# A change to a kernel

A Trainium2 kernel in raw Bass for eight cores. Each change is traced through the code before it is run; then its result is given, and at the end why.

## The inputs

From the reference program:

~~~python
kernel_name = 'mk_recurrent_d1_jaxref_1024_9c03bb'
def setup_inputs(seed: int = 0):
    np.random.seed(seed)
    _w = jnp.asarray
    def _L0_attn_setup():
        import jax, jax.numpy as jnp
        import numpy as np
        EMBED_DIM = 1024
        NUM_HEADS = 16
        HEAD_DIM = EMBED_DIM // NUM_HEADS
        BATCH = 2
        SEQ = 2048
        key = jax.random.key(seed)
        ks = jax.random.split(key, 9)
        f16 = jnp.float16
        def w(k):
            return (jax.random.normal(k, (EMBED_DIM, EMBED_DIM), dtype=jnp.float32) * 0.02).astype(f16)
        def b(k):
            return (jax.random.normal(k, (EMBED_DIM,), dtype=jnp.float32) * 0.02).astype(f16)
        hidden = (jax.random.normal(ks[0], (BATCH, SEQ, EMBED_DIM), dtype=jnp.float32) * 0.5).astype(f16)
        return {'hidden_states': hidden, 'wq': w(ks[1]), 'bq': b(ks[2]), 'wk': w(ks[3]), 'bk': b(ks[4]), 'wv': w(ks[5]), 'bv': b(ks[6]), 'wo': w(ks[7]), 'bo': b(ks[8])}
    _L0_attn_in = _L0_attn_setup()
    def _L0_ffn_setup():
        import jax, jax.numpy as jnp
        import numpy as np
        R = 64
        key = jax.random.key(seed)
        k1, k2, k3 = jax.random.split(key, 3)
        B, S, D_IN, D_OUT = (8, 4096, 1024, 1024)
        x = jax.random.normal(k1, (B, S, D_IN), dtype=jnp.float32)
        weight = jax.random.normal(k2, (D_OUT, D_IN), dtype=jnp.float32) * (1.0 / np.sqrt(D_IN))
        disha = jax.random.normal(k3, (R, D_OUT), dtype=jnp.float32) * 0.01
        return {'x': x, 'weight': weight, 'disha': disha}
    _L0_ffn_in = _L0_ffn_setup()
    _d = {
        "L0_attn_hidden_states": _L0_attn_in["hidden_states"],
        "L0_attn_wq": _L0_attn_in["wq"],
        "L0_attn_bq": _L0_attn_in["bq"],
        "L0_attn_wk": _L0_attn_in["wk"],
        "L0_attn_bk": _L0_attn_in["bk"],
        "L0_attn_wv": _L0_attn_in["wv"],
        "L0_attn_bv": _L0_attn_in["bv"],
        "L0_attn_wo": _L0_attn_in["wo"],
        "L0_attn_bo": _L0_attn_in["bo"],
        "L0_ffn_weight": _L0_ffn_in["weight"],
        "L0_ffn_disha": _L0_ffn_in["disha"],
    }
    _x0 = _d["L0_attn_hidden_states"]
    _d["L0_attn_hidden_states"] = jax.random.normal(jax.random.fold_in(jax.random.key(seed), 1), (8, 2048, 1024), dtype=_x0.dtype)
    del _x0
    return _d
~~~

## The kernel

This version passes the check below. Lines that stand in the diff are not repeated here, as marked.

~~~python
import numpy as np
import concourse.bass as bass
import concourse.mybir as mybir
from concourse.bass_utils import run_bass_kernel_spmd
from contextlib import ExitStack
F32 = mybir.dt.float32
F16 = mybir.dt.float16
AF = mybir.ActivationFunctionType
ALU = mybir.AluOpType
T, E, H, D = 2048, 1024, 16, 64
NP = 128
NTT = T // NP
# ... lines 13 to 19 stand in the diff
    out, u = [], 0
    for tc in range(NTC):
        for p in range(NPAIR):
            for sc in range(0, 4 * tc + 4, 2):
                out.append((tc, p, [(u + i, sc + i, max(0, sc + i - 4 * tc) * NP) for i in range(2)]))
                u += 2
# ... lines 26 to 58 stand in the diff
        return n
    def evict(n):
        kind = tiles[n][0]
        order.append(("EV", n) + tiles[n])
# ... lines 63 to 79 stand in the diff
        else:
            order.append(("MM", n, 0, ECH))
            advance(ECH * MM_US)
        evict(n)
    def ln(tt):
        order.append(("LNS", tt))
        later(2.5, "LNR", tt)
# ... lines 87 to 94 stand in the diff
    for tt in range(4):
        n = tile("T", tt)
        order.append(("T", n, tt))
        evict(n)
        if tt < 2:
            order += [("LNS", tt + 2), ("LNR", tt + 2)]
        if tt < 3:
            order.append(("LNA", tt + 1))
        for h in range(2):
# ... lines 104 to 110 stand in the diff
    def fill(q, count):
        done = 0
        while done < count and (q or cur[0] is not None):
            if cur[0] is None:
                w = q.pop(0)
# ... lines 116 to 127 stand in the diff
            advance((b - a) * MM_US)
            done += b - a
            cur[1] = b
            if b == ECH:
                evict(n)
                cur[0] = None
        return done
    lag = []
    def values(b):
        tc, p, units = bs[b]
        order.append(("PV", b))
# ... lines 139 to 154 stand in the diff
            if units[0][1] == 0:
                while p > 0 and any(w[0] in "KQ" and w[1:] == (tc, p) for w in q):
# ... lines 157 to 193 stand in the diff
    for i, n in enumerate(last):
        if i >= 6:
# ... lines 196 to 209 stand in the diff
    bqk_d = nc.dram_tensor("bqk", [NP, 2 * ECH], F16, kind="ExternalInput").ap()
    bv_d = nc.dram_tensor("bv", [1, E], F16, kind="ExternalInput").ap()
    bo_d = nc.dram_tensor("bo", [1, E], F16, kind="ExternalInput").ap()
    tri_d = nc.dram_tensor("tri", [NP, NP], F16, kind="ExternalInput").ap()
    eye_d = nc.dram_tensor("eye", [NP, NP], F16, kind="ExternalInput").ap()
    out_d = nc.dram_tensor("out", [T, E], F32, kind="ExternalOutput").ap()
    base = (nc.sbuf_base + 31) // 32 * 32
    top = nc.sbuf_top
    used = 0
    def at(name, shape, dtype, off=None):
        nonlocal used
        per = int(np.prod(shape[1:])) * mybir.dt.size(dtype)
        if off is None:
            off = used
            used += (per + 31) // 32 * 32
# ... lines 225 to 245 stand in the diff
    tmp = at("tmp", [NP, 512], F32, o_xn)
    tri = at("tri_sb", [NP, NP], F16)
    eye = at("eye_sb", [NP, NP], F16)
    o_bvo = used
    bvb = at("bvb", [NP, E], F16)
    bob = at("bob", [NP, E], F16, o_bvo)
    st6 = [at(f"st6_{i}", [NP, 12], F32) for i in range(2)]
    mv = [at(f"mv_{i}", [NP, 2], F32) for i in range(2)]
    lnv = [at(f"lnv_{i}", [NP, 1], F32) for i in range(2)]
    rstd = [at(f"rstd_{i}", [NP, 1], F32) for i in range(2)]
    neg2 = at("neg2", [NP, 1], F32)
# ... lines 257 to 266 stand in the diff
    masks = list(np.cumsum([1 if sc >= 4 * tc else 0 for _, tc, _, sc, _ in UNITS]))
    nth, seen = [], {}
    for t in TILES:
        nth.append(seen.get(t[0], 0))
        seen[t[0]] = nth[-1] + 1
    o_nth = {t[1:]: nth[n] for n, t in enumerate(TILES) if t[0] == "O"}
    tile_no = {t: n for n, t in enumerate(TILES)}
    def bank_of(n):
        k = n - (len(TILES) - 8)
        if k < 0 or k >= 6:
            return n % 2
        return (n % 2) if k < 2 else 2 + (k - 2)
    with ExitStack() as ctx:
        e = ctx.enter_context
        PSS = e(nc.psum_tensor("PSS", [NP, 4, 512], F32))
        PSO = e(nc.psum_tensor("PSO", [NP, 2, 512], F32))
        PSF = e(nc.psum_tensor("PSF", [NP, 2, 512], F32))
        sem = lambda n: e(nc.semaphore(n))
        s_eye, s_tri, s_bqk16, s_bv, s_bo, s_d2 = (sem(n) for n in ("s_eye", "s_tri", "s_bqk16", "s_bv", "s_bo", "s_d2"))
        s_wv = [sem(f"s_wv{i}") for i in range(2)]
        s_wo = sem("s_wo")
        s_wqk = [sem(f"s_wqk{i}") for i in range(3)]
        s_wt = [sem(f"s_wt{i}") for i in range(2)]
        s_xf = [sem(f"s_xf{i}") for i in range(4)]
# ... lines 291 to 326 stand in the diff
                if t[0] == "WQK":
                    c = t[1]
                    if c >= 3:
                        sp.wait_ge(s_tile, tile_no["Q", (c - 3) // 8, (c - 3) % 8] + 1)
                    sp.dma_start(out=wqk[c % 3][:], in_=wqk_d[c % 8].rearrange(
                        "p (a e o) -> p a e o", a=2, e=ECH)).then_inc(s_wqk[c % 3], 16)
                elif t[0] == "XL" and t[1] >= 4:
                    tt = t[1]
# ... lines 335 to 388 stand in the diff
            def bank_free(n):
                if n >= 2 and bank_of(n) < 2:
                    before = n - 2 if n < len(TILES) - 2 else n - 6
                    pe.wait_ge(s_ev[TILES[before][0]], nth[before] + 1)
            for t in ORDER:
                if t[0] == "T":
                    _, n, tt = t
                    pe.wait_ge(s_xn, tt + 1)
                    bank_free(n)
                    for j in range(ECH):
                        ins = pe.transpose(psT[n % 2][:, j * NP:(j + 1) * NP], xn[:, j * NP:(j + 1) * NP], eye[:])
                    ins.then_inc(s_tile, 1)
                elif t[0] == "MM":
                    _, n, a, b = t
                    kind, i, j = TILES[n]
                    if a == 0:
                        bank_free(n)
                        if kind == "V":
                            pe.wait_ge(s_ev["T"], i + 1)
                            pe.wait_ge(s_wv[j], 16)
                        elif kind in "KQ":
# ... lines 410 to 416 stand in the diff
                            if bank_of(n) >= 2:
                                pe.wait_ge(s_exp, len(UNITS))
                    elif kind == "O" and i >= 12:
# ... lines 420 to 426 stand in the diff
                            l, r = wqk[(8 * i + j) % 3][:, 1, ec, :], keys(i, ec)
                        elif kind == "G":
                            l, r = XG[:, i + 1, ec, :], Weff[:, ec, j * 512:(j + 1) * 512]
                        else:
                            l, r = QA[i // 4][:, ec, i % 4 * NP:(i % 4 + 1) * NP], wo[:, ec, j * 512:(j + 1) * 512]
                        ins = pe.matmul(ps(n), l, r, start=ec == 0, stop=ec == ECH - 1)
                    if b == ECH:
                        ins.then_inc(s_tile, 1)
                elif t[0] == "S":
                    tc, p, units = BS[t[1]]
                    if units[0][1] == 0:
                        pe.wait_ge(s_ev["K"], 8 * tc + p + 1)
                        pe.wait_ge(s_ev["Q"], 8 * tc + p + 1)
                    for i, (u, sc, off) in enumerate(units):
                        if u >= 2:
                            pe.wait_ge(s_exp, u - 1)
                        for h in range(2):
                            ins = pe.matmul(PSS[:, 2 * i + h, off:512],
                                            KT[64 * h:64 * h + 64, p, sc * NP:(sc + 1) * NP],
                                            QA[tc][64 * h:64 * h + 64, p, off:512], start=True, stop=True)
                        ins.then_inc(s_s, 1)
                elif t[0] == "PV":
                    tc, p, units = BS[t[1]]
                    for u, sc, off in units:
                        if sc >= 4 * tc:
                            pe.wait_ge(s_mask, int(masks[u]))
# ... lines 453 to 468 stand in the diff
                    if tt < 4:
                        x = xfirst[tt]
                        dve.wait_ge(s_xf[tt], 16)
                    else:
                        x = xin[tt % 2]
                        dve.wait_ge(s_x[tt % 2], 16 * (tt // 2 - 1))
                    if tt >= 2:
                        dve.wait_ge(s_mv, tt - 1)
                    dve.bn_stats(st6[tt % 2][:, 0:6], x[:, 0:512]).then_inc(s_st, 1)
                    dve.bn_stats(st6[tt % 2][:, 6:12], x[:, 512:1024]).then_inc(s_st, 1)
                    dve.wait_ge(s_st, 2 * tt + 2)
                    if tt >= 2:
                        dve.wait_ge(s_xn, tt - 1)
                    dve.bn_aggr(mv[tt % 2][:], st6[tt % 2][:]).then_inc(s_mv, 1)
                elif t[0] == "LNA":
                    tt = t[1]
                    dve.wait_ge(s_rstd, tt + 1)
                    if tt >= 1:
                        dve.wait_ge(s_tile, tile_no["T", tt - 1] + 1)
                    x = xfirst[tt] if tt < 4 else xin[tt % 2]
# ... lines 489 to 499 stand in the diff
                elif t[0] == "EV" and t[2] == "V":
# ... lines 501 to 510 stand in the diff
                elif t[0] == "EV" and t[2] in "KQ":
                    _, n, kind, tc, p = t
                    if kind == "K" and tc + p == 0:
                        dve.wait_ge(s_bqk16, 16)
                        dve.tensor_copy(bqk[:], bqk16[:]).then_inc(s_cst, 1)
                        dve.wait_ge(s_cst, 1)
                    dve.wait_ge(s_tile, n + 1)
                    if kind == "K":
                        dve.tensor_scalar(KT[:, p, tc * 512:(tc + 1) * 512], ps(n), bqk[:, p:p + 1], None,
# ... lines 520 to 560 stand in the diff
            act.preload_act_table_set(EXP_SET)
            act.wait_ge(s_cst0, 1)
            for t in ORDER:
                if t[0] == "LNR":
                    tt = t[1]
                    act.wait_ge(s_mv, tt + 1)
                    if tt >= 2:
                        act.wait_ge(s_xn, tt - 1)
                    act.activation(lnv[tt % 2][:], mv[tt % 2][:, 1:2], AF.Ln, bias=epsc[:]).then_inc(s_ln, 1)
                    act.wait_ge(s_ln, tt + 1)
                    act.activation(rstd[tt % 2][:], lnv[tt % 2][:], AF.Exp, scale=-0.5).then_inc(s_rstd, 1)
                elif t[0] == "SILU":
                    act.preload_act_table(AF.Silu)
                elif t[0] == "EXP":
                    act.preload_act_table_set(EXP_SET)
                elif t[0] == "EV" and t[2] == "G":
                    _, n, _, tt, h = t
# ... lines 578 to 595 stand in the diff
                    tc, p, units = BS[t[1]]
                    for u, sc, off in units:
                        if sc >= 4 * tc:
                            pool.wait_ge(s_exp, u + 1)
                            a = PT[u % 6][:, :, off:off + NP]
                            pool.tensor_tensor(a, a, tri2, ALU.mult).then_inc(s_mask, 1)
# ... lines 602 to 619 stand in the diff
    x = np.asarray(inputs["L0_attn_hidden_states"])
    wq = np.asarray(inputs["L0_attn_wq"])
    wk = np.asarray(inputs["L0_attn_wk"])
    wv = np.asarray(inputs["L0_attn_wv"])
    wo = np.asarray(inputs["L0_attn_wo"])
    bq = np.asarray(inputs["L0_attn_bq"])
    bk = np.asarray(inputs["L0_attn_bk"])
    bv = np.asarray(inputs["L0_attn_bv"])
    bo = np.asarray(inputs["L0_attn_bo"])
    w = np.asarray(inputs["L0_ffn_weight"])
    disha = np.asarray(inputs["L0_ffn_disha"])
    def by_pair(a):
        return a.reshape(NPAIR, NP, ECH, NP).transpose(0, 3, 2, 1)
    def by_row(a):
# ... lines 634 to 640 stand in the diff
        bv=np.ascontiguousarray(bv.reshape(1, E)),
        bo=np.ascontiguousarray(bo.reshape(1, E)),
        tri=np.triu(np.ones((NP, NP), dtype=f16)),
        eye=np.eye(NP, dtype=f16),
    )
    return [dict(x=np.ascontiguousarray(x[b]), **common) for b in range(8)]
def kernel(**inputs):
    in_maps = make_inputs(inputs)
    nc = build_program()
    res = run_bass_kernel_spmd(nc, in_maps, core_ids=list(range(8)))
    return np.stack([res.results[b]["out"] for b in range(8)], axis=0)
~~~

## The check

Each version is built for the chip and then run in the instruction-level simulator with its race detector on. The run must end, and the outputs must be finite and agree with the reference within bounds. A version can fail by a data race, a semaphore race, a deadlock, NaN or inf, wrong values, a read of memory that it has not written, or a refusal by the build. The simulator fills memory that was never written with NaN and refuses most reads of bytes that still belong to an earlier tile.

## Change 1, to the kernel above

~~~diff
--- before.py
+++ after.py
@@ -13,7 +13,6 @@
 ECH = E // NP
 NTC = 4
 NPAIR = H // 2
-VW = 130
 MM_US = 0.2155
 EXP_SET = "natural_log_exp_and_others"
 def batches():
@@ -26,33 +25,48 @@
     return out
 def fillers(tc):
     q = []
-    if tc < 3:
-        n = 4 * (tc + 1)
-        for p in range(1, NPAIR):
-            q += [("K", tc, p), ("Q", tc, p)]
+    n = 4 * (tc + 1)
+    for p in range(1, NPAIR):
+        q += [("K", tc, p), ("Q", tc, p)]
+        if tc < 3:
             if 2 <= p <= 5:
                 q.append(("T", n + p - 2))
             if p <= 4:
                 q.append(("LN", n + p - 1))
+        if tc == 0 and p >= 4:
+            q += [("WEFF", 2 * p - 8), ("WEFF", 2 * p - 7)]
+        if tc == 1 and p <= 4:
+            q += [("WEFF", 2 * p + 6), ("WEFF", 2 * p + 7)]
+        if (tc, p) in GATES:
+            q.append(("GB",) + GATES[tc, p])
+    if tc < 3:
         q += [("V", tt, h) for tt in range(n, n + 4) for h in range(2)]
         q += [("K", tc + 1, 0), ("Q", tc + 1, 0)]
+        if (tc, 8) in GATES:
+            q.append(("GB",) + GATES[tc, 8])
     else:
-        for p in range(1, NPAIR):
-            q += [("K", tc, p), ("Q", tc, p)]
+        q += [("GB", 14, 15), ("WO",), ("GAP", 40)]
         q += [("O", tt, h) for tt in range(12) for h in range(2)]
     return q
-GATES = {(1, 4): 0, (2, 4): 1, (3, 3): 2, (3, 6): 3}
+GATES = {(1, 5): (0, 1), (1, 8): (2, 3), (2, 2): (4, 5), (2, 5): (6, 7), (2, 8): (8, 9), (3, 3): (10, 11),
+         (3, 7): (12, 13)}
+WEIGHT = {"T": 2, "LN": 0, "WEFF": 0, "WO": 0, "GB": 4 * ECH}
+BOUNDARY = 16
+def weight(w):
+    return w[1] if w[0] == "GAP" else WEIGHT.get(w[0], ECH)
 def schedule():
     order, due, tiles = [], [], []
     now = [0.0]
     bs = batches()
     def later(us, *token):
         due.append((now[0] + us, len(due), token))
+    burst = [False]
     def advance(us):
         now[0] += us
         for d in sorted(x for x in due if x[0] <= now[0]):
-            due.remove(d)
-            order.append(d[2])
+            if not (burst[0] and d[2][0] in ("LNR", "LNA", "XL")):
+                due.remove(d)
+                order.append(d[2])
     def tile(kind, *which):
         n = len(tiles)
         tiles.append((kind,) + which)
@@ -63,17 +77,16 @@
         if kind == "Q" and tiles[n][1] * 8 + tiles[n][2] + 3 < 32:
             order.append(("WQK", tiles[n][1] * 8 + tiles[n][2] + 3))
         if kind == "V" and tiles[n][1:] == (NTT - 1, 1):
-            order.append(("WO",))
+            order.append(("BO",))
         if kind == "O":
-            later(2.0, "ST", tiles[n][1], tiles[n][2])
-    def start(n):
-        if tiles[n][0] == "O":
-            if tiles[n][2] == 0:
-                order.append(("XR", tiles[n][1]))
-            order.append(("XB", tiles[n][1], tiles[n][2]))
+            tt, h = tiles[n][1:]
+            later(2.5, "ST", tt, h)
+            if h == 1 and tt + 2 < 12:
+                later(2.5, "XR", tt + 2)
+            if (tt, h) == (3, 1):
+                order.append(("XF",))
     def whole(kind, *which):
         n = tile(kind, *which)
-        start(n)
         if kind == "T":
             order.append(("T", n) + which)
             advance(0.6)
@@ -87,8 +100,6 @@
         later(4.0, "LNA", tt)
         if tt + 2 < NTT:
             later(5.5, "XL", tt + 2)
-    for tt in range(4):
-        order.append(("XL", tt))
     for c in range(3):
         order.append(("WQK", c))
     order += [("LNS", 0), ("LNR", 0), ("LNS", 1), ("LNR", 1), ("LNA", 0)]
@@ -104,7 +115,7 @@
             whole("V", tt, h)
     for tt in (4, 5):
         order.append(("XL", tt))
-    order.append(("WEFF",))
+    order += [("WL", 0), ("WL", 1)]
     whole("K", 0, 0)
     whole("Q", 0, 0)
     cur = [None, 0]
@@ -116,12 +127,32 @@
                 if w[0] == "LN":
                     ln(w[1])
                     continue
+                if w[0] == "WEFF":
+                    order.append(w)
+                    if w[1] + 2 < 2 * ECH:
+                        order.append(("WL", w[1] + 2))
+                    continue
+                if w[0] == "WO":
+                    order.append(w)
+                    continue
+                if w[0] == "GAP":
+                    done += w[1]
+                    continue
                 if w[0] == "T":
                     whole(*w)
                     done += 2
                     continue
+                if w[0] == "GB":
+                    order.append(("SILU",))
+                    burst[0] = True
+                    for tt in w[1:]:
+                        for h in range(2):
+                            whole("G", tt, h)
+                    burst[0] = False
+                    order.append(("EXP",))
+                    done += 4 * ECH
+                    continue
                 cur[0], cur[1] = tile(*w), 0
-                start(cur[0])
             n, a = cur
             b = min(ECH, a + count - done)
             order.append(("MM", n, a, b))
@@ -139,16 +170,19 @@
         advance(sum(2 * (512 - off) for _, _, off in units) / 2400)
         if units[1][1] == 4 * tc + 3:
             k = tc * 8 + p
-            order.append(("OST", k))
+            order.append(("LNK", k))
             if k < 31:
-                later(5.0, "RCP", k)
-                later(8.0, "BC", k)
-                later(11.0, "NRM", k)
+                later(2.2, "NRM", k)
+            return True
+        return False
+    xb = [(tt, h) for tt in range(12, 16) for h in range(2)]
     for tc in range(NTC):
         q = fillers(tc)
-        total = sum({"T": 2, "LN": 0}.get(w[0], ECH) for w in q)
-        weight = sum(1024 - u[0][2] - u[1][2] for c, _, u in bs if c == tc)
+        total = sum(weight(w) for w in q)
+        columns = sum(1024 - u[0][2] - u[1][2] for c, _, u in bs if c == tc)
         seen = emitted = 0
+        if tc == 3:
+            order += [("XR", 0), ("XR", 1)]
         for b, (c, p, units) in enumerate(bs):
             if c != tc:
                 continue
@@ -157,37 +191,24 @@
                     emitted += fill(q, ECH)
                 if cur[0] is not None and tiles[cur[0]][0] in "KQ":
                     emitted += fill(q, ECH - cur[1])
-                if (tc, p) in GATES:
-                    if cur[0] is not None:
-                        emitted += fill(q, ECH - cur[1])
-                    g = GATES[tc, p]
-                    order.append(("SILU",))
-                    for tt in range(4 * g, 4 * g + 4):
-                        for h in range(2):
-                            whole("G", tt, h)
-                    order.append(("EXP",))
-            order.append(("S", b))
+            order += [("S", b), ("E", b, 0)]
             n = sum(512 - off for _, _, off in units)
             advance(n / 2400 + 0.2)
             lag.append(b)
-            if len(lag) > 2:
-                values(lag.pop(0))
+            end = len(lag) > 2 and values(lag.pop(0))
+            order.append(("E", b, 1))
+            if tc == 3 and p >= 6 and units[0][1] % 4 == 2 and xb:
+                order.append(("XB",) + xb.pop(0))
             seen += n
-            want = total * seen // weight - emitted
+            want = max(total * seen // columns - emitted, BOUNDARY if end else 0)
             if want > 0:
                 emitted += fill(q, want)
         emitted += fill(q, 10000)
     while lag:
         values(lag.pop(0))
     last = [tile("O", tt, h) for tt in range(12, 16) for h in range(2)]
-    order.append(("RCP", 31))
-    order.append(("BC", 31))
-    for n in last[:3]:
-        start(n)
     for n in last[:6]:
         order.append(("MM", n, 0, ECH - 1))
-        advance(7 * MM_US)
-    advance(100.0)
     order.append(("NRM", 31))
     for n in last[:6]:
         order.append(("MM", n, ECH - 1, ECH))
@@ -196,14 +217,14 @@
             order.append(("MM", n, 0, ECH))
         order.append(("EV", n) + tiles[n])
         order.append(("ST",) + tiles[n][1:])
-        if i + 3 < 8:
-            start(last[i + 3])
+    advance(100.0)
+    assert not due and not xb
     return order, tiles
 def build_program():
     nc = bass.Bass("TRN2", target_bir_lowering=False)
     x_d = nc.dram_tensor("x", [T, E], F16, kind="ExternalInput").ap()
     wqk_d = nc.dram_tensor("wqk", [NPAIR, NP, 2 * ECH * NP], F16, kind="ExternalInput").ap()
-    wv_d = nc.dram_tensor("wv", [NP, ECH, E], F16, kind="ExternalInput").ap()
+    wv_d = nc.dram_tensor("wv", [2, NP, ECH, 512], F16, kind="ExternalInput").ap()
     wo_d = nc.dram_tensor("wo", [NP, ECH, E], F16, kind="ExternalInput").ap()
     wT_d = nc.dram_tensor("wT", [E, E], F32, kind="ExternalInput").ap()
     disha_d = nc.dram_tensor("disha", [64, E], F32, kind="ExternalInput").ap()
@@ -225,21 +246,22 @@
         assert base + off + per <= top, (name, off, per, top - base)
         return nc.alloc_sbuf_tensor_at(name, shape, dtype, offset=base + off)
     KT = at("KT", [NP, ECH, T], F16)
-    Vp = at("Vp", [NP, NTT, NPAIR, VW], F16)
+    Vp = at("Vp", [NP, NTT, NPAIR, 192], F16)
     XG = at("XG", [NP, NTT + 1, ECH, NP], F16)
     o_QA = used
-    QA = [at(f"QA{i}", [NP, ECH, 512], F16) for i in range(NTC)]
+    QA = [at(f"QA{i}", [NP, ECH, 512], F16) for i in range(NTC - 1)]
+    o_weff = used
     Weff = at("Weff", [NP, ECH, E], F16)
-    o_wvo = used
-    wv = at("wv_sb", [NP, ECH, E], F16)
-    wo = at("wo_sb", [NP, ECH, E], F16, o_wvo)
+    o_wv = used
+    wv = at("wv_sb", [NP, 2, ECH, 512], F16)
+    wo = at("wo_sb", [NP, ECH, E], F16, o_weff)
+    QA.append(at("QA3", [NP, ECH, 512], F16, o_wv))
+    esb = [at(f"esb{i}", [NP, 512], F32, o_wv + 8192 + 2048 * i) for i in range(4)]
+    o_wqk = used
     wqk = [at(f"wqk{i}", [NP, 2, ECH, NP], F16) for i in range(3)]
     o_PT = used
     PT = [at(f"PT{i}", [NP, 2, 512], F16) for i in range(6)]
-    stage = [at(f"stage{i}", [NP, 2, 512], F16) for i in range(2)]
-    Rb = [at(f"Rb{i}", [NP, 512], F16) for i in range(2)]
-    o_esb = used
-    esb = [at(f"esb{i}", [NP, 512], F32) for i in range(3)]
+    Rb = [at(f"Rb{i}", [NP, 512], F32) for i in range(2)]
     xin = [at(f"xin{i}", [NP, E], F16) for i in range(2)]
     o_xn = used
     xn = at("xn", [NP, E], F16)
@@ -257,10 +279,13 @@
     epsc = at("epsc", [NP, 1], F32)
     bqk16 = at("bqk16", [NP, 2 * ECH], F16)
     bqk = at("bqk", [NP, 2 * ECH], F32)
-    lsp = [at(f"lsp{i}", [NP, 8], F16) for i in range(2)]
     xfirst = [at(f"xfirst{i}", [NP, E], F16, o_PT + 2048 * i) for i in range(4)]
-    wbuf = [at(f"wbuf{i}", [NP, E], F32, o_QA + 2 * 8192 + 4096 * i) for i in range(2)]
-    D2 = at("D2", [NP, E], F32, o_esb)
+    wbuf = [at(f"wbuf{i}", [NP, 512], F32, o_QA + 2 * 8192 + 2048 * i) for i in range(2)]
+    D2 = at("D2", [NP, E], F32, o_QA + 2 * 8192 + 4096)
+    xlast = [at(f"xlast{i}", [NP, E], F16, o_QA + 2048 * i) for i in range(4)]
+    elast = [at(f"elast{i}", [NP, 512], F32, o_wqk + 2048 * i if i < 6 else o_QA + 8192 + 2048 * (i - 6))
+             for i in range(8)]
+    tlast = [at(f"tlast{i}", [NP, 512], F32, o_PT + 2048 * i) for i in range(6)]
     ORDER, TILES = schedule()
     BS = batches()
     UNITS = [(u, tc, p, sc, off) for tc, p, units in BS for u, sc, off in units]
@@ -291,36 +316,34 @@
         s_x = [sem(f"s_x{i}") for i in range(2)]
         s_ones, s_cst, s_cst0, s_weff = sem("s_ones"), sem("s_cst"), sem("s_cst0"), sem("s_weff")
         s_st, s_mv, s_ln, s_rstd, s_xn = (sem(n) for n in ("s_st", "s_mv", "s_ln", "s_rstd", "s_xn"))
+        s_xl = sem("s_xl")
         s_tile = sem("s_tile")
         s_ev = {k: sem(f"s_ev{k}") for k in "TVKQGO"}
         s_s, s_exp, s_mask, s_pv = sem("s_s"), sem("s_exp"), sem("s_mask"), sem("s_pv")
-        s_ost, s_rcp, s_nrm = sem("s_ost"), sem("s_rcp"), sem("s_nrm")
-        s_lrow = [sem(f"s_lrow{i}") for i in range(2)]
-        s_rrow = [sem(f"s_rrow{i}") for i in range(2)]
-        s_rb = [sem(f"s_rb{i}") for i in range(2)]
-        s_bog, s_xb, s_add = sem("s_bog"), sem("s_xb"), sem("s_add")
-        s_out = [sem(f"s_out{i}") for i in range(3)]
+        s_lnl, s_rb, s_nrm = sem("s_lnl"), sem("s_rb"), sem("s_nrm")
+        s_mul, s_add, s_addp, s_bog, s_xb = (sem(n) for n in ("s_mul", "s_add", "s_addp", "s_bog", "s_xb"))
+        s_out = [sem(f"s_out{i}") for i in range(4)]
+        s_outlast = sem("s_outlast")
         block = e(nc.Block())
         def ps(n):
             b = bank_of(n)
             return PSF[:, b, :] if b < 2 else PSS[:, b - 2, :]
         psT = [PSF.ap().bitcast(F16)[:, i, :] for i in range(2)]
         tri2 = bass.AP(tri.ap().tensor, tri.ap().offset, [list(tri.ap().ap[0]), [0, 2], [1, NP]])
-        vones = Vp[:, :, :, 64:66].rearrange("p t q c -> p (t q) c")
-        def spread(row):
-            return bass.AP(row.tensor, row.offset, [list(row.ap[0]), [0, 64], [1, 512]])
+        def out_buffer(m):
+            return esb[m % 4] if m < 24 else elast[m - 24]
         def keys(tc, ec):
             return XG[:, 4 * tc + 1:4 * tc + 5, ec, :]
         @block.sync
         def sync_program(sp):
             sp.dma_start(out=xfirst[0][:], in_=x_d[0:NP, :]).then_inc(s_xf[0], 16)
             sp.dma_start(out=eye[:], in_=eye_d).then_inc(s_eye, 16)
-            for tt in range(1, 4):
+            for tt in range(1, 3):
                 sp.dma_start(out=xfirst[tt][:], in_=x_d[tt * NP:(tt + 1) * NP, :]).then_inc(s_xf[tt], 16)
-            for h in range(2):
-                sp.dma_start(out=wv[:, :, h * 512:(h + 1) * 512],
-                             in_=wv_d[:, :, h * 512:(h + 1) * 512]).then_inc(s_wv[h], 16)
+            sp.dma_start(out=wv[:, 0], in_=wv_d[0]).then_inc(s_wv[0], 16)
+            sp.dma_start(out=xfirst[3][:], in_=x_d[3 * NP:4 * NP, :]).then_inc(s_xf[3], 16)
             sp.dma_start(out=bvb[:], in_=bv_d.to_broadcast([NP, E])).then_inc(s_bv, 16)
+            sp.dma_start(out=wv[:, 1], in_=wv_d[1]).then_inc(s_wv[1], 16)
             sp.dma_start(out=bqk16[:], in_=bqk_d).then_inc(s_bqk16, 16)
             sp.dma_start(out=tri[:], in_=tri_d).then_inc(s_tri, 16)
             for t in ORDER:
@@ -335,54 +358,44 @@
                     if tt >= 6:
                         sp.wait_ge(s_xn, tt - 1)
                     sp.dma_start(out=xin[tt % 2][:], in_=x_d[tt * NP:(tt + 1) * NP, :]).then_inc(s_x[tt % 2], 16)
-                elif t[0] == "WEFF":
-                    sp.dma_start(out=D2[0:64, :], in_=disha_d).then_inc(s_d2, 16)
-                    sp.dma_start(out=D2[64:128, :], in_=disha_d).then_inc(s_d2, 16)
-                    for ec in range(ECH):
-                        if ec >= 2:
-                            sp.wait_ge(s_weff, ec - 1)
-                        sp.dma_start(out=wbuf[ec % 2][:], in_=wT_d[ec * NP:(ec + 1) * NP, :]).then_inc(s_wt[ec % 2], 16)
-                elif t[0] == "WO":
-                    sp.wait_ge(s_tile, tile_no["V", NTT - 1, 1] + 1)
-                    sp.dma_start(out=wo[:], in_=wo_d).then_inc(s_wo, 16)
+                elif t[0] == "WL":
+                    i, ec, h = t[1], t[1] // 2, t[1] % 2
+                    if i == 0:
+                        sp.dma_start(out=D2[0:64, :], in_=disha_d).then_inc(s_d2, 16)
+                        sp.dma_start(out=D2[64:128, :], in_=disha_d).then_inc(s_d2, 16)
+                    if i >= 2:
+                        sp.wait_ge(s_weff, i - 1)
+                    sp.dma_start(out=wbuf[h][:], in_=wT_d[ec * NP:(ec + 1) * NP, h * 512:(h + 1) * 512]).then_inc(
+                        s_wt[h], 16)
+                elif t[0] == "BO":
                     sp.wait_ge(s_ev["V"], 2 * NTT)
                     sp.dma_start(out=bob[:], in_=bo_d.to_broadcast([NP, E])).then_inc(s_bo, 16)
-                elif t[0] == "OST":
-                    k = t[1]
-                    sp.wait_ge(s_ost, k + 1)
-                    sp.dma_start(out=lsp[k % 2][0:64, :], in_=stage[k % 2][64:65, 0, :].rearrange(
-                        "o (a b) -> o a b", b=8)).then_inc(s_lrow[k % 2], 16)
-                    sp.dma_start(out=lsp[k % 2][64:128, :], in_=stage[k % 2][63:64, 1, :].rearrange(
-                        "o (a b) -> o a b", b=8)).then_inc(s_lrow[k % 2], 16)
-                elif t[0] == "RCP":
-                    k = t[1]
-                    sp.wait_ge(s_rcp, k + 1)
-                    for h in range(2):
-                        sp.dma_start(out=stage[k % 2][96 + h:97 + h, 0, :].rearrange("o (a b) -> o a b", b=8),
-                                     in_=lsp[k % 2][64 * h:64 * h + 64, :]).then_inc(s_rrow[k % 2], 16)
-                elif t[0] == "BC":
-                    k = t[1]
-                    sp.wait_ge(s_rrow[k % 2], 32 * (k // 2 + 1))
-                    if k >= 2:
-                        sp.wait_ge(s_nrm, k - 1)
-                    for h in range(2):
-                        sp.dma_start(out=Rb[k % 2][64 * h:64 * h + 64, :],
-                                     in_=spread(stage[k % 2][96 + h:97 + h, 0, :])).then_inc(s_rb[k % 2], 16)
+                elif t[0] == "WO":
+                    sp.wait_ge(s_tile, tile_no["G", NTT - 1, 1] + 1)
+                    sp.dma_start(out=wo[:], in_=wo_d).then_inc(s_wo, 16)
                 elif t[0] == "XR":
                     tt = t[1]
-                    if tt >= 2:
-                        sp.wait_ge(s_xb, o_nth[tt - 2, 1] + 1)
+                    if tt < 2:
+                        sp.wait_ge(s_xn, 15 + tt)
                     else:
-                        sp.wait_ge(s_xn, NTT)
+                        sp.wait_ge(s_add, 2 * tt - 2)
                     sp.dma_start(out=xin[tt % 2][:], in_=x_d[tt * NP:(tt + 1) * NP, :]).then_inc(s_x[tt % 2], 16)
+                elif t[0] == "XF":
+                    sp.wait_ge(s_tile, tile_no["O", 3, 1] + 1)
+                    for i in range(4):
+                        sp.dma_start(out=xlast[i][:], in_=x_d[(12 + i) * NP:(13 + i) * NP, :]).then_inc(s_xl, 16)
                 elif t[0] == "ST":
                     _, tt, h = t
                     m = o_nth[tt, h]
-                    sp.wait_ge(s_add, m + 1)
+                    if m >= 24 and m % 2 == 0:
+                        sp.wait_ge(s_addp, (m - 24) // 2 + 1)
+                    else:
+                        sp.wait_ge(s_add, m + 1 if m < 24 else 24 + (m - 24) // 2 + 1)
                     sp.dma_start(out=out_d[tt * NP:(tt + 1) * NP, h * 512:(h + 1) * 512],
-                                 in_=esb[m % 3][:]).then_inc(s_out[m % 3], 16)
-            for i in range(3):
-                sp.wait_ge(s_out[i], 16 * len(range(i, 32, 3)))
+                                 in_=out_buffer(m)[:]).then_inc(s_out[m % 4] if m < 24 else s_outlast, 16)
+            for i in range(4):
+                sp.wait_ge(s_out[i], 16 * len(range(i, 24, 4)))
+            sp.wait_ge(s_outlast, 16 * 8)
         @block.tensor
         def tensor_program(pe):
             pe.wait_ge(s_eye, 16)
@@ -410,7 +423,7 @@
                             pe.wait_ge(s_ev["T"], 4 * i + 4)
                             pe.wait_ge(s_wqk[(8 * i + j) % 3], 16 * ((8 * i + j) // 3 + 1))
                         elif kind == "G":
-                            pe.wait_ge(s_weff, ECH)
+                            pe.wait_ge(s_weff, 2 * ECH)
                         else:
                             pe.wait_ge(s_nrm, 8 * (i // 4) + 8 - (b < ECH and i >= 12))
                             pe.wait_ge(s_wo, 16)
@@ -420,7 +433,7 @@
                         pe.wait_ge(s_nrm, 32)
                     for ec in range(a, b):
                         if kind == "V":
-                            l, r = XG[:, i + 1, ec, :], wv[:, ec, j * 512:(j + 1) * 512]
+                            l, r = XG[:, i + 1, ec, :], wv[:, j, ec, :]
                         elif kind == "K":
                             l, r = wqk[(8 * i + j) % 3][:, 0, ec, :], keys(i, ec)
                         elif kind == "Q":
@@ -453,16 +466,17 @@
                         else:
                             pe.wait_ge(s_exp, u + 1)
                         if sc == 0 and u > 0:
-                            pe.wait_ge(s_ost, 8 * tc + p)
+                            pe.wait_ge(s_nrm, 8 * tc + p)
                         pe.wait_ge(s_ev["V"], 2 * sc + p // 4 + 1)
+                        if u == 0:
+                            pe.wait_ge(s_ones, 1)
                         first, last = sc == 0, sc == 4 * tc + 3
                         pe.matmul(PSO[:, 0, off:512], Vp[:, sc, p, 0:128], PT[u % 6][:, 0, off:512],
                                   start=first, stop=last)
-                        pe.matmul(PSO[:, 1, off:512], Vp[:, sc, p, 2:130], PT[u % 6][:, 1, off:512],
+                        pe.matmul(PSO[:, 1, off:512], Vp[:, sc, p, 64:192], PT[u % 6][:, 1, off:512],
                                   start=first, stop=last).then_inc(s_pv, 1)
         @block.vector
         def vector_program(dve):
-            dve.memset(vones, 1.0).then_inc(s_ones, 1)
             for t in ORDER:
                 if t[0] == "LNS":
                     tt = t[1]
@@ -489,11 +503,13 @@
                     dve.tensor_scalar(xn[:], x[:], mv[tt % 2][:, 0:1], rstd[tt % 2][:],
                                       ALU.subtract, ALU.mult).then_inc(s_xn, 1)
                 elif t[0] == "WEFF":
-                    dve.wait_ge(s_d2, 32)
-                    for ec in range(ECH):
-                        dve.wait_ge(s_wt[ec % 2], 16 * (ec // 2 + 1))
-                        dve.tensor_add(Weff[:, ec, :], wbuf[ec % 2][:], D2[:]).then_inc(s_weff, 1)
-                elif t[0] == "EV" and t[2] == "T":
+                    ec, h = t[1] // 2, t[1] % 2
+                    c = slice(h * 512, (h + 1) * 512)
+                    if t[1] == 0:
+                        dve.wait_ge(s_d2, 32)
+                    dve.wait_ge(s_wt[h], 16 * (ec + 1))
+                    dve.tensor_add(Weff[:, ec, c], wbuf[h][:], D2[:, c]).then_inc(s_weff, 1)
+                elif t[0] == "EV" and t[2] == "T" and t[3] >= 4:
                     _, n, _, tt = t
                     dve.wait_ge(s_tile, n + 1)
                     dve.tensor_copy(XG[:, tt + 1, :, :].rearrange("p a b -> p (a b)"), psT[n % 2]).then_inc(s_ev["T"], 1)
@@ -501,10 +517,9 @@
                     _, n, _, tt, h = t
                     if tt + h == 0:
                         dve.wait_ge(s_bv, 16)
-                        dve.wait_ge(s_ones, 1)
                     dve.wait_ge(s_tile, n + 1)
                     v = Vp[:, tt, 4 * h:4 * h + 4, :]
-                    v = bass.AP(v.tensor, v.offset, [list(v.ap[0]), [VW, 4], [66, 2], [1, 64]])
+                    v = bass.AP(v.tensor, v.offset, [list(v.ap[0]), [192, 4], [128, 2], [1, 64]])
                     dve.tensor_tensor(v, ps(n).rearrange("p (a b c) -> p a b c", a=4, b=2),
                                       bvb[:, h * 512:(h + 1) * 512].rearrange("p (a b c) -> p a b c", a=4, b=2),
                                       ALU.add).then_inc(s_ev["V"], 1)
@@ -520,41 +535,45 @@
                                           ALU.add).then_inc(s_ev["K"], 1)
                     else:
                         if tc == 2 and p == 0:
-                            dve.wait_ge(s_weff, ECH)
+                            dve.wait_ge(s_weff, 2 * ECH)
                         dve.tensor_scalar(QA[tc][:, p, :], ps(n), bqk[:, 8 + p:9 + p], None,
                                           ALU.add).then_inc(s_ev["Q"], 1)
                 elif t[0] == "EV" and t[2] == "O":
                     _, n, _, tt, h = t
                     m = nth[n]
+                    c = slice(h * 512, (h + 1) * 512)
+                    g = XG[:, tt, 4 * h:4 * h + 4, :].rearrange("p a b -> p (a b)")
                     dve.wait_ge(s_tile, n + 1)
-                    if m >= 1:
-                        dve.wait_ge(s_add, m)
                     dve.wait_ge(s_ev["G"], 2 * tt + h + 1)
-                    g = XG[:, tt, 4 * h:4 * h + 4, :].rearrange("p a b -> p (a b)")
-                    dve.tensor_tensor(tmp[:], ps(n), g, ALU.mult).then_inc(s_ev["O"], 1)
-                    dve.wait_ge(s_xb, m + 1)
-                    dve.wait_ge(s_ev["O"], m + 1)
-                    dve.tensor_tensor(esb[m % 3][:], esb[m % 3][:], tmp[:], ALU.add).then_inc(s_add, 1)
-                elif t[0] == "OST":
-                    k = t[1]
-                    tc, p = k // 8, k % 8
-                    dve.wait_ge(s_pv, sum(8 * (4 * c + 4) for c in range(tc)) + (p + 1) * (4 * tc + 4))
-                    if k >= 2:
-                        dve.wait_ge(s_nrm, k - 1)
-                    dve.tensor_copy(stage[k % 2][0:66, 0, :], PSO[0:66, 0, :])
-                    dve.tensor_copy(stage[k % 2][:, 1, :], PSO[:, 1, :]).then_inc(s_ost, 1)
-                elif t[0] == "RCP":
-                    k = t[1]
-                    dve.wait_ge(s_lrow[k % 2], 32 * (k // 2 + 1))
-                    with nc.allow_low_precision(reason="1/l in f16"):
-                        dve.reciprocal(lsp[k % 2][:], lsp[k % 2][:]).then_inc(s_rcp, 1)
+                    if m < 24:
+                        if m == 0:
+                            dve.wait_ge(s_bo, 16)
+                        else:
+                            dve.wait_ge(s_add, m)
+                        dve.tensor_tensor(tmp[:], ps(n), bob[:, c], ALU.add).then_inc(s_ev["O"], 1)
+                        dve.wait_ge(s_ev["O"], m + 1)
+                        dve.tensor_tensor(tmp[:], tmp[:], g, ALU.mult).then_inc(s_mul, 1)
+                        dve.wait_ge(s_mul, m + 1)
+                        dve.wait_ge(s_x[tt % 2], 16 * (6 + tt // 2 + 1))
+                        if m >= 4:
+                            dve.wait_ge(s_out[m % 4], 16 * (m // 4))
+                        dve.tensor_tensor(esb[m % 4][:], tmp[:], xin[tt % 2][:, c], ALU.add).then_inc(s_add, 1)
+                    else:
+                        if m == 30:
+                            dve.wait_ge(s_addp, 1)
+                            dve.wait_ge(s_add, 25)
+                        t_m = tlast[(m - 24) % 6]
+                        dve.tensor_tensor(t_m[:], ps(n), g, ALU.mult).then_inc(s_ev["O"], 1)
+                        if m % 2 == 1:
+                            dve.wait_ge(s_ev["O"], m + 1)
+                            dve.wait_ge(s_xb, m - 23)
+                            dve.tensor_tensor(out_buffer(m)[:], out_buffer(m)[:], t_m[:], ALU.add).then_inc(s_add, 1)
                 elif t[0] == "NRM":
                     k = t[1]
                     tc, p = k // 8, k % 8
-                    dve.wait_ge(s_rb[k % 2], 32 * (k // 2 + 1))
-                    dve.wait_ge(s_ost, k + 1)
-                    dve.tensor_tensor(QA[tc][0:64, p, :], stage[k % 2][0:64, 0, :], Rb[k % 2][0:64, :], ALU.mult)
-                    dve.tensor_tensor(QA[tc][64:128, p, :], stage[k % 2][64:128, 1, :], Rb[k % 2][64:128, :],
+                    dve.wait_ge(s_rb, k + 1)
+                    dve.tensor_tensor(QA[tc][0:64, p, :], PSO[0:64, 0, :], Rb[k % 2][0:64, :], ALU.mult)
+                    dve.tensor_tensor(QA[tc][64:128, p, :], PSO[64:128, 1, :], Rb[k % 2][64:128, :],
                                       ALU.mult).then_inc(s_nrm, 1)
         @block.scalar
         def scalar_program(act):
@@ -578,18 +597,35 @@
                     act.wait_ge(s_tile, n + 1)
                     g = XG[:, tt, 4 * h:4 * h + 4, :].rearrange("p a b -> p (a b)")
                     act.activation(g, ps(n), AF.Silu).then_inc(s_ev["G"], 1)
-                elif t[0] == "S":
+                elif t[0] == "EV" and t[2] == "T" and t[3] < 4:
+                    _, n, _, tt = t
+                    act.wait_ge(s_tile, n + 1)
+                    act.activation(XG[:, tt + 1, :, :].rearrange("p a b -> p (a b)"), psT[n % 2],
+                                   AF.Copy).then_inc(s_ev["T"], 1)
+                elif t[0] == "E":
                     tc, p, units = BS[t[1]]
-                    for i, (u, sc, off) in enumerate(units):
-                        act.wait_ge(s_s, u + 1)
-                        if u >= 6:
-                            act.wait_ge(s_pv, u - 5)
-                        act.activation(PT[u % 6][:, :, off:512], PSS[:, 2 * i:2 * i + 2, off:512],
-                                       AF.Exp, bias=neg2[:], scale=0.125).then_inc(s_exp, 1)
+                    u, sc, off = units[t[2]]
+                    act.wait_ge(s_s, u + 1)
+                    if u >= 6:
+                        act.wait_ge(s_pv, u - 5)
+                    act.activation(PT[u % 6][:, :, off:512], PSS[:, 2 * t[2]:2 * t[2] + 2, off:512],
+                                   AF.Exp, bias=neg2[:], scale=0.125).then_inc(s_exp, 1)
+                elif t[0] == "LNK":
+                    k = t[1]
+                    tc, p = k // 8, k % 8
+                    act.wait_ge(s_pv, sum(8 * (4 * c + 4) for c in range(tc)) + (p + 1) * (4 * tc + 4))
+                    if k >= 2:
+                        act.wait_ge(s_nrm, k - 1)
+                    R = Rb[k % 2]
+                    act.activation(R[0:64, :], PSO[64:128, 0, :], AF.Ln)
+                    act.activation(R[64:128, :], PSO[0:64, 1, :], AF.Ln).then_inc(s_lnl, 1)
+                    act.wait_ge(s_lnl, k + 1)
+                    act.activation(R[:], R[:], AF.Exp, scale=-1.0).then_inc(s_rb, 1)
         @block.gpsimd
         def gpsimd_program(pool):
             pool.memset(neg2[:], -2.0)
             pool.memset(epsc[:], 1e-5).then_inc(s_cst0, 1)
+            pool.memset(Vp[:, :, :, 64:128].rearrange("p t q c -> p (t q) c"), 1.0).then_inc(s_ones, 1)
             pool.wait_ge(s_tri, 16)
             for t in ORDER:
                 if t[0] == "S":
@@ -602,18 +638,26 @@
                 elif t[0] == "XB":
                     _, tt, h = t
                     m = o_nth[tt, h]
-                    if m == 0:
+                    c = slice(h * 512, (h + 1) * 512)
+                    if m == 24:
                         pool.wait_ge(s_bo, 16)
-                        pool.wait_ge(s_weff, ECH)
-                    if m >= 3:
-                        pool.wait_ge(s_out[m % 3], 16 * (m // 3))
+                        pool.wait_ge(s_xl, 64)
+                        pool.wait_ge(s_tile, tile_no["Q", 3, 7] + 1)
+                    if m == 30:
+                        pool.wait_ge(s_tile, tile_no["O", 7, 1] + 1)
                     pool.wait_ge(s_ev["G"], 2 * tt + h + 1)
                     g = XG[:, tt, 4 * h:4 * h + 4, :].rearrange("p a b -> p (a b)")
-                    pool.tensor_tensor(esb[m % 3][:], bob[:, h * 512:(h + 1) * 512], g, ALU.mult).then_inc(s_bog, 1)
-                    pool.wait_ge(s_bog, m + 1)
-                    pool.wait_ge(s_x[tt % 2], 16 * (6 + tt // 2 + 1))
-                    pool.tensor_tensor(esb[m % 3][:], esb[m % 3][:], xin[tt % 2][:, h * 512:(h + 1) * 512],
+                    pool.tensor_tensor(out_buffer(m)[:], bob[:, c], g, ALU.mult).then_inc(s_bog, 1)
+                    pool.wait_ge(s_bog, m - 23)
+                    pool.tensor_tensor(out_buffer(m)[:], out_buffer(m)[:], xlast[tt - 12][:, c],
                                        ALU.add).then_inc(s_xb, 1)
+                elif t[0] == "EV" and t[2] == "O":
+                    _, n, _, tt, h = t
+                    m = nth[n]
+                    if m >= 24 and m % 2 == 0:
+                        pool.wait_ge(s_ev["O"], m + 1)
+                        pool.tensor_tensor(out_buffer(m)[:], out_buffer(m)[:], tlast[(m - 24) % 6][:],
+                                           ALU.add).then_inc(s_addp, 1)
     return nc
 def make_inputs(inputs):
     f16 = np.float16
@@ -634,7 +678,7 @@
         return np.ascontiguousarray(a.reshape(E, ECH, NP).transpose(2, 1, 0))
     common = dict(
         wqk=np.ascontiguousarray(np.stack([by_pair(wk), by_pair(wq)], axis=2)).reshape(NPAIR, NP, 2 * ECH * NP),
-        wv=by_row(wv), wo=by_row(wo),
+        wv=np.ascontiguousarray(by_row(wv).reshape(NP, ECH, 2, 512).transpose(2, 0, 1, 3)), wo=by_row(wo),
         wT=np.ascontiguousarray(w.T.astype(np.float32)),
         disha=np.ascontiguousarray(disha.astype(np.float32)),
         bqk=np.ascontiguousarray(np.concatenate([bk.reshape(ECH, NP).T, bq.reshape(ECH, NP).T], axis=1)),
~~~

### Trace

1. Hunks in order.
- Constants: `VW` goes. `fillers` gains WEFF, GB, WO and GAP items; `GATES` is remapped; `BOUNDARY = 16`; `advance` holds LNR/LNA/XL during a burst.
- Scheduler: ST/XR/XF/BO tokens, `("E", b, i)`, `("LNK", k)`, NRM after 2.2, XB in tc 3.
- SBUF: Vp rows are 192 wide; QA3 and `esb` lie over `wv`; `wo` lies over Weff; `wbuf`/D2 over QA2; `xlast` over QA0; `elast` over wqk and QA1; `tlast` over PT.
- Semaphores: s_lnl, s_rb, s_mul, s_addp, s_xl, s_outlast, four s_out.
- SP, PE, DVE, ACT and Pool follow; T evictions 0..3 move to ACT; the ones memset moves to Pool; `wv` is repacked on the host.

2. Space. Vp grows by 16*8*62*2 = 15872 bytes. Removed: QA3 8192, stage 4096, esb 6144, lsp 64. Rb grows by 2048. Net is -576, so it fits.

3. Ones and V. `Vp[:, :, :, 64:128]` gets ones; the V eviction `[192, 4], [128, 2], [1, 64]` fills 0..63 and 128..191. PE slices 0:128 and 64:192 put the sums in PSO[64:128, 0] and PSO[0:64, 1], exactly what LNK reads. Can PE read early? `if u == 0: pe.wait_ge(s_ones, 1)` closes it. Pool and DVE write disjoint bytes concurrently; no byte is shared.

4. LNK/NRM. ACT waits for s_pv, writes both halves of R by Ln, waits `s_lnl k+1`, then Exp with scale -1 gives 1/l. ACT is strict FIFO, so the second Ln's count covers the first. R is reused after `s_nrm k-1`. PSO is overwritten only after `s_nrm, 8 * tc + p`. In NRM each multiply has one PSUM input, and the operands share start partitions.

5. Can NRM be placed behind an eviction that depends on a blocked PV? LNK is followed by a fill of at least 16, or 3.45 us, above 2.2, wherever the queue still holds that much. At tc 0, b=15, only about 8 units remain (1.72 us), but the next S adds 0.63 and NRM comes out before PV(14). At GAP, `done` jumps 40 with no time passing; NRM may then follow the next PV. The overshoot leaves no want for the next three batches, so no DVE eviction stands between.

6. T against LNA. LNA is due 4.0 after LN; if T came first, PE and DVE would block each other. tc 0 by hand: b=0 fills 17: K1, Q1, LN4, one of K2. b=1 fills 8, elapsed 2.30. b=2 finishes Q2 (3.81), then S gives 4.38, before T4. T4, LN5 and K3 follow. b=3 forces 16: 1.72 + 0.68 + 1.72 = 4.13 at the end of Q3, so LNA5 precedes T5 by 0.13. LN6 reaches 4.55 at the end of b=4. LN7: 2.80, 3.45, then S 4.02, before T7. Later tcs need K and Q (3.45) plus at least one S and PV (0.68). The order holds, narrowly.

7. Bursts. GB(4,5) follows LN13. LNR/LNA13 are held until after EXP; the next advance releases them, and T13 lies behind K3 and Q3. No E or LNK lies inside a burst, so the Silu set is never read by Exp.

8. XG. G(tt) writes slot tt, holding x of tile tt-1. GB(8,9) overwrites slot 9 after all K/Q of tc 2; GB(12,13) overwrites slot 13 after K7/Q7 of tc 3. `s_tile n+1` on ACT, with matmuls completing in program order, covers all reads.

9. s_ev["T"] now has two producers. ACT makes 1..4, DVE 5..16. K(0,0) waits for 4 on PE before T4 is transposed, and DVE waits for that tile. The increments are therefore ordered and no threshold is ambiguous.

10. Weff. WL i waits `s_weff, i - 1`, so WEFF i-2 has read that buffer. s_wt[h] reaches 16*(ec+1) with one load outstanding. Items 0..7 are in tc 0 and 8..15 in tc 1 through p=4, before GB(0,1). Q(2,0) writes QA2 after `s_weff, 2 * ECH`. `wo` is loaded after tile G(15,1), the last Weff reader.

11. wv aliases. Q(3,0) is created after V(15,1), so its s_tile wait covers the last wv read; the same holds for `esb`. wv is 2*8*512*2 = 16384, equal to 8192 + 4*2048. The host transpose matches `wv[:, j, ec, :]`.

12. O tiles m<24. m=0: s_bo 16; tmp over xn, whose last transpose is older. m=5: s_add 5, s_mul 6, s_x for tt=2 is 16*8, s_out[1] 16. m=23: s_add 23, s_out[3] 80. XR(tt) waits s_add 2tt-2, the second half of tt-2. XR 0/1 wait s_xn 15/16, the last readers of xin.

13. Last row. XF waits for O(3,1), the last QA0 reader; four loads on s_xl, waited at the full 64. XB(24) is at p=6, sc=2. Would Pool block there while PE needs masks? O(3,1) ends at queue weight 248+64 = 312, and emission before that batch is at least 440*45568/59392 = 337. XB(30) needs O(7,1), weight 376, against 422. Neither waits on a later token.

14. Tail buffers. `tlast` writes follow s_tile, after all PV reads. m=30 waits s_addp 1 and s_add 25, freeing slots 0 and 1; m=31 inherits this. Pool's even add reads its own XB result; the following odd XB's s_bog wait sits between them, and cores keep their own partitions. ST waits are m=24: s_addp 1, m=25: s_add 25, m=31: s_add 28. Late ST(11,*) tokens may fall behind the final stores, which use elast and need no s_out.

15. PSUM. The last tiles in PSS wait `s_exp, len(UNITS)`. E(b,1) needs PV only from batch b-3, already issued. ACT evictions free their banks by s_ev as DVE did. The branch condition `bank_of(n) >= 2` is printed and is unchanged.

16. Weighing. No printed line yields a fault. The riskiest new access is `elast` over wqk/QA1, closed by the waits on tiles Q(3,7) and O(7,1). The residual risk is the slim token margins of step 6 and the shared Vp rows of step 3. The forecast is a pass.

Verdict before the run: it passes the check (chance of passing: 80 in 100).

### Result

The version passed the check. It also gave the right result on a Trainium2 chip.

## Why change 1 passed

A near version deadlocked:

~~~text
DeadlockException: Deadlock detected!
simulate(): machine quiescent with 5 timeline(s) still parked — deadlock:
  Core 0: PE waits for PL, PL waits for SP, SP waits for DVE, DVE waits for PE.
  Core 0: PE is stuck at I-4280 (EventSemaphore, just before kernel.py:473): s_mask (Sem139) is 120 and must be >= 121. PL I-6929 (TensorTensor, kernel.py:636) would add 1, but comes 15 instructions after I-6914, where PL is stuck; 7 more instructions would add to it.
[cut]
~~~

From that version to this one:

~~~diff
--- before.py
+++ after.py
@@ -284,5 +284,6 @@
     D2 = at("D2", [NP, E], F32, o_QA + 2 * 8192 + 4096)
     xlast = [at(f"xlast{i}", [NP, E], F16, o_QA + 2048 * i) for i in range(4)]
-    elast = [at(f"elast{i}", [NP, 512], F32, o_wqk + 2048 * i) for i in range(6)]
+    elast = [at(f"elast{i}", [NP, 512], F32, o_wqk + 2048 * i if i < 6 else o_QA + 8192 + 2048 * (i - 6))
+             for i in range(8)]
     tlast = [at(f"tlast{i}", [NP, 512], F32, o_PT + 2048 * i) for i in range(6)]
     ORDER, TILES = schedule()
@@ -331,5 +332,5 @@
         tri2 = bass.AP(tri.ap().tensor, tri.ap().offset, [list(tri.ap().ap[0]), [0, 2], [1, NP]])
         def out_buffer(m):
-            return esb[m % 4] if m < 26 else elast[m - 26]
+            return esb[m % 4] if m < 24 else elast[m - 24]
         def keys(tc, ec):
             return XG[:, 4 * tc + 1:4 * tc + 5, ec, :]
@@ -392,8 +393,8 @@
                         sp.wait_ge(s_add, m + 1 if m < 24 else 24 + (m - 24) // 2 + 1)
                     sp.dma_start(out=out_d[tt * NP:(tt + 1) * NP, h * 512:(h + 1) * 512],
-                                 in_=out_buffer(m)[:]).then_inc(s_out[m % 4] if m < 26 else s_outlast, 16)
+                                 in_=out_buffer(m)[:]).then_inc(s_out[m % 4] if m < 24 else s_outlast, 16)
             for i in range(4):
-                sp.wait_ge(s_out[i], 16 * len(range(i, 26, 4)))
-            sp.wait_ge(s_outlast, 16 * 6)
+                sp.wait_ge(s_out[i], 16 * len(range(i, 24, 4)))
+            sp.wait_ge(s_outlast, 16 * 8)
         @block.tensor
         def tensor_program(pe):
@@ -643,6 +644,6 @@
                         pool.wait_ge(s_xl, 64)
                         pool.wait_ge(s_tile, tile_no["Q", 3, 7] + 1)
-                    if m < 26:
-                        pool.wait_ge(s_out[m % 4], 16 * (m // 4))
+                    if m == 30:
+                        pool.wait_ge(s_tile, tile_no["O", 7, 1] + 1)
                     pool.wait_ge(s_ev["G"], 2 * tt + h + 1)
                     g = XG[:, tt, 4 * h:4 * h + 4, :].rearrange("p a b -> p (a b)")
~~~

The break point is what Pool waits for before an early `XB`. These tokens enter the order at `p >= 6` of `tc == 3`, and on Pool the diagonal masks of the same pair follow the first three of its four `XB` tokens.

The near version put m = 24 and 25 in `esb` and waited for `s_out[m % 4]` at `16 * (m // 4)`, which is 96 for m = 24. That needs the stores of m = 0, 4, ..., 20. O tile m = 20 ends at queue weight 248 + 168 = 416, while only 337 units are emitted before `XB` of m = 24.

The message shows the cycle. PE needs `s_mask` 121, the first mask of pair 6 (24·4 + 6·4 = 120 precede it). PL waits for SP's store, SP for DVE's add, and DVE for PE's tile. The message does not print I-6914, but its count names it: from the `s_out[0]` wait of m = 24 there are 4 more instructions of that `XB`, 5 of m = 25, 4 of m = 26, and the `s_exp` wait and product of the first mask of pair 6, which makes 15.

The passing version gives all eight last tiles `elast`. Its waits name work already issued on PE: `tile_no["Q", 3, 7] + 1` (weight 144) for m = 24, and `tile_no["O", 7, 1] + 1` (376, against 422 emitted) for m = 30. `s_xl` at 64 needs only O(3,1), at 312.

The rule comes from the code's in-order waits, and the message confirms it.

The trace in hindsight. Step 13 decided it: it asked "Would Pool block there while PE needs masks?" and answered with 312 against 337 and 376 against 422. All four recount correctly, from 440 units over 59392 columns. Step 14 recounts too: m = 31 waits `s_add` 28. Step 6's margin of 0.13 recounts as 4.13 against 4.0. Step 15 rested on the unchanged branch condition and said so. The pass settles the doubts of step 16: the token order of step 6 builds a schedule that ends, and the shared `Vp` rows raise no race. The chip run separately gave the right result.

To carry over. When a change lets an in-order engine prefill output buffers early, check that each wait there names work the other engines issue before they next need that engine; here, compare the awaited tile's queue weight with the units emitted at that token.
